# A change to a kernel

A Trainium2 kernel in raw Bass. Each change is traced through the code before it is run; then its result is given, and at the end why.

## The inputs

From the reference program:

~~~python
kernel_name = 'mk_flamingo_gated_d2_seqx_r8_3686c6'
~~~

The reference program's inputs, by name, type and shape:

~~~text
x: float32 [8, 56, 128]
ctx_1024: float32 [8, 1500, 128]
g_xattn: float32 [2]
g_ffn: float32 [2]
L0_ffn_gamma_x: float32 [128]
L0_ffn_gamma_slot: float32 [128]
L0_ffn_slot_embeds: float32 [8, 64, 128]
L0_ffn_w1: float32 [128, 512]
L0_ffn_w2: float32 [512, 128]
L1_xattn_W: float32 [128, 256]
L1_xattn_b: float32 [128]
L1_ffn_W1: float32 [8, 128, 512]
L1_ffn_b1: float32 [8, 512]
L1_ffn_W2: float32 [8, 512, 128]
L1_ffn_b2: float32 [8, 128]
L1_ffn_gate_w: float32 [128, 8]
L1_ffn_gate_b: float32 [8]
L1_ffn_temperature: float32 []
~~~

## The kernel

This version passes the check below. Parts that the changes do not touch are left out, as marked.

~~~python
from contextlib import ExitStack
import concourse.bass as bass
from concourse import mybir
F32 = mybir.dt.float32
BF16 = mybir.dt.bfloat16
F16 = mybir.dt.float16
I32 = mybir.dt.int32
ALU = mybir.AluOpType
ACT = mybir.ActivationFunctionType
AX = mybir.AxisListType
P = 128
LN_EPS = 1e-5
RMS_EPS = 1e-12
# ... lines 14 to 16 left out
def gated_stack(nc, x, ctx_in, g_xattn, g_ffn, gamma_x, gamma_slot, slot_embeds, w1, w2, Wc, bc,
                eW1, eb1, eW2, eb2, gate_w, gate_b, temperature, out):
    B, S, D = x.shape
    L = ctx_in.shape[1]
    LPB = P // B
    C = LPB - 1
    N = L // C
    R = N + 1
    STEPS = S + C - 1
    TT = B // 2
    SP = P // 2
    NS, NT, _ = slot_embeds.shape
    SLOTS = NS * NT
    KS = SLOTS // P
    HID = w1.shape[1]
    Q = HID // P
    E = eW1.shape[0]
# ... lines 34 to 38 left out
    THIRDS = 3
    TC = C // THIRDS
    TN = TC * N
# ... lines 42 to 45 left out
    TP = SP + S
# ... lines 47 to 53 left out
    SPANS = [(DG * n, DG * n + DG) for n in range(STEPS // DG - 1)] + [(STEPS - DG, STEPS - 2), (STEPS - 2, STEPS)]
    NSP = len(SPANS)
    SMALL_AT = 2
    SLOTS_AT = 7
    EXIT = 16384.0
    TIE = 2.0 ** -60
# ... lines 60 to 68 stand in the diff
    LAST_BANKS = (6, 7, 0, 1)
    START_WARM = 16
    with ExitStack() as stack:
        def sb(name, shape, dt=F32):
            return stack.enter_context(nc.sbuf_tensor(name, shape, dt))
        def sem(name):
            return stack.enter_context(nc.semaphore(name))
        ctx_n = sb("ctx_n", [P, B * C, D])
        region_x = sb("region_x", [P, B * L])
        squares = region_x[:, 0:4 * TC * D].rearrange("p (r h c d) -> p r h c d", r=2, h=2, d=D)
# ... lines 79 to 99 left out
        NHR = 2 * HG
        h_s = region_x[:, 0:NHR * HID].rearrange("p (r f) -> p r f", r=NHR)
        y_t = region_d[:, 6144:6144 + Q * B * SP].rearrange("p (q n) -> p q n", q=Q)
        z_s = region_d[:, 8192:8192 + HID]
# ... lines 104 to 107 left out
        x_s = sb("x_s", [P, TT, D])
        xn_s = sb("xn_s", [P, TT, D])
        xt_s = sb("xt_s", [P, B * SP])
# ... lines 111 to 117 left out
        mv = sb("mv", [P, TT, 2])
        eps = sb("eps", [P, 1])
        tab_s = sb("tab_s", [P, 1])
        vr = sb("vr", [P, 2, TT])
        den = sb("den", [P, TT])
        fac = sb("fac", [P, TT])
        ident = sb("ident", [P, P])
        ones = sb("ones", [P, P])
        aa_n = sb("aa_n", [P, P])
        junk_v = sb("junk_v", [P, 2, D])
# ... lines 128 to 138 left out
        keys = sb("keys", [P, STEPS + 1])
        lane_sel = sb("lane_sel", [P, B])
        keys_x = sb("keys_x", [P, B, S + 1])
# ... lines 142 to 149 stand in the diff
        tgf = sb("tgf", [P, 2])
        tgr = sb("tgr", [P, TT])
        gam_x = sb("gam_x", [P, 1])
        gam_s = sb("gam_s", [P, 1])
        se_n = sb("se_n", [P, KS, D])
        se_sq = sb("se_sq", [P, KS])
        se_r = sb("se_r", [P, KS])
        se_t = sb("se_t", [P, SLOTS])
        w1_s = sb("w1_s", [P, HID])
        w2_s = sb("w2_s", [P, Q, D])
        wc_n = sb("wc_n", [P, 2, D])
        wc_t = sb("wc_t", [P, 2, D])
        bc_s = sb("bc_s", [1, D])
        b1_n = sb("b1_n", [E * Q, P])
        b12_t = sb("b12_t", [P, E * Q + E])
        b1_t, b2_t = b12_t[:, 0:E * Q], b12_t[:, E * Q:E * Q + E]
# ... lines 166 to 188 left out
        ps = stack.enter_context(nc.psum_tensor("ps", [P, 8, 512], F32))
# ... lines 190 to 199 left out
        var_up = sem("var_up")
        root_up = sem("root_up")
        dve_c = sem("dve_c")
        xn_up = sem("xn_up")
        xt_ps = sem("xt_ps")
        xt_up = sem("xt_up")
# ... lines 206 to 208 left out
        small_up = sem("small_up")
# ... lines 210 to 221 left out
        exit_up = sem("exit_up")
# ... lines 223 to 225 left out
        scaled_i_up = sem("scaled_i_up")
        below_up = sem("below_up")
        keys_up = sem("keys_up")
        keys_a = sem("keys_a")
        keys_z = sem("keys_z")
# ... lines 231 to 237 stand in the diff
        ld_ps = sem("ld_ps")
        ld_sub = sem("ld_sub")
        ld_exp = sem("ld_exp")
# ... lines 241 to 250 left out
        z_up = sem("z_up")
        y_ps = sem("y_ps")
        y_up = sem("y_up")
        hy_used = sem("hy_used")
        f0_ps = sem("f0_ps")
        f0_used = sem("f0_used")
        xa_ps = sem("xa_ps")
# ... lines 258 to 280 left out
        g_in = sem("g_in")
# ... lines 282 to 284 left out
        def bank(i):
            return ps[:, i, :]
# ... lines 287 to 306 left out
        CT_BANKS, PROD_BANKS, TURN_BANKS = (0, 1, 2), (3, 4), (5, 6)
# ... lines 308 to 317 left out
        def _(sp):
# ... lines 319 to 333 left out
            sp.dma_start(gx_b[:, :], g_xattn.unsqueeze(0).to_broadcast([P, 2])).then_inc(g_in, 16)
            sp.dma_start(gf_b[:, :], g_ffn.unsqueeze(0).to_broadcast([P, 2])).then_inc(g_in, 16)
# ... lines 336 to 345 left out
            ):
                sp.dma_start(dst, src).then_inc(small_in, 16)
# ... lines 348 to 350 left out
            sp.wait_ge(exit_ps, NSP)
# ... lines 352 to 355 left out
            for e in range(E):
                sp.dma_start(wt_b[:, e, :], wt_rows[e:e + 1, :].to_broadcast([P, B * S])).then_inc(wt_in[e], 16)
            for t in range(0, TT, 2):
                sp.wait_ge(fin_up, t + 2)
                for h in range(2):
                    sp.dma_start(out[2 * t + h:2 * t + 4:2, :, :].rearrange("t s d -> s t d"),
                                 x_s[SP * h:SP * h + S, t:t + 2, :]).then_inc(out_done, 16)
            sp.wait_ge(out_done, 16 * TT)
        @block.gpsimd
        def _(pool):
            g = nc.gpsimd
            g.memset(eps[:, :], LN_EPS).then_inc(consts, 1)
            g.memset(ident[:, :], 0.0).then_inc(consts, 1)
            g.memset(ones[:, :], 1.0).then_inc(consts, 1)
# ... lines 370 to 389 left out
            for u in range(UN):
# ... lines 391 to 399 left out
                g.tensor_tensor(squares[0:N, u % 2, :, :, :], rows, rows, ALU.mult).then_inc(sq_up, 1)
            pool.wait_ge(dist_ps, ND)
            g.memset(mask[0:N, :, :, S:SP], 0.0).then_inc(pads2, 1)
            pool.wait_ge(exp_ps, 2 * TT)
            g.memset(disp_e[:, :, :, S:SP], 0.0).then_inc(pads2, 1)
            pool.wait_ge(hy_used, B * KS)
            pool.wait_ge(f0_used, TT)
            g.memset(acc_t.rearrange("p (b s) -> p b s", b=B)[:, :, S:SP], 0.0).then_inc(pads2, 1)
            pool.wait_ge(hy_used, B * KS)
            g.memset(ht_s[:, (E - 1) % 2, :, :].rearrange("p q (b s) -> p (q b) s", b=B)[:, :, S:SP], 0.0).then_inc(pads2, 1)
# ... lines 410 to 433 stand in the diff
                act.wait_ge(ctx_ps, i + 1)
                if i >= RINGC:
                    act.wait_ge(prod_ps, u - RINGC // 2 + 1)
                a.activation(ctx_t[:, i % RINGC, :], bank(CT_BANKS[i % 3])[:, 0:TN], ACT.Copy,
                             accum_out=csum_g[:, 2 * q + h, t:t + 1]).then_inc(ctx_up, 1)
            def rows_out(u):
# ... lines 440 to 445 left out
                a.activation(rows_s[:, u % 2, :], bank(PROD_BANKS[u % 2])[:, 0:TN], ACT.Identity,
                             bias=bb_n[:, q:q + 1]).then_inc(rows_up, 1)
            def distances(n, at):
# ... lines 449 to 451 left out
                a.activation(rows, spread(at, s1 - s0), ACT.Relu).then_inc(relu_up, 1)
                act.wait_ge(relu_up, n + 1)
                a.activation(rows, rows, ACT.Sqrt).then_inc(dist_up, 1)
            for u in range(UN + 1):
# ... lines 456 to 458 left out
                if u == 0:
                    act.wait_ge(xt_ps, TT)
                    a.activation(xt_s[:, :], bank(7), ACT.Copy, scale=-2.0).then_inc(xt_up, 2)
# ... lines 462 to 467 left out
            for n in range(WEIGH_LAG + NSP):
                if EARLY <= n < ND:
                    distances(n, n % 3)
                if 0 <= n - SIGN_LAG < NSP:
# ... lines 472 to 475 left out
                    a.activation(rows, rows, ACT.Sign, bias=tiny[:, 0:1]).then_inc(sign_up, 1)
                if 0 <= n - EXIT_LAG < NSP:
# ... lines 478 to 480 left out
                    a.activation(up_r[:, ring(s0):ring(s0) + s1 - s0, :], spread(Z_BANKS[m % 2], s1 - s0),
                                 ACT.Sign).then_inc(exit_up, 1)
                if 0 <= n - WEIGH_LAG < NSP:
# ... lines 484 to 486 left out
                    if m == 0:
                        act.wait_ge(aa_pool, UN)
                    a.activation(move_w[:, s0:s1, 1:R], spread(W_BANKS[m % 2], s1 - s0),
# ... lines 490 to 496 stand in the diff
                    for k in range(KS):
                        a.activation(se_t[:, k * D:(k + 1) * D], se_n[:, k, :], ACT.Square,
                                     accum_out=se_sq[:, k:k + 1]).then_inc(se_sum, 1)
                    act.wait_ge(se_sum, KS)
                    a.activation(se_r[:, :], se_sq[:, :], ACT.Sqrt, scale=1.0 / D).then_inc(se_root, 1)
            act.wait_ge(se_inv, 1)
            for k in range(KS):
# ... lines 504 to 517 stand in the diff
                if c >= 2:
# ... lines 519 to 528 stand in the diff
            xw_out(0)
            xw_out(1)
            tokens_out(2, 2, gam_x[:, 0:1])
            tokens_out(2, 3, gam_x[:, 0:1])
            def combine_exp(t):
                act.wait_ge(lc_max, t + 1)
                a.activation(comb_e[:, t, :], bank(1 + t), ACT.Exp, bias=c_nmax[:, t:t + 1],
# ... lines 536 to 538 left out
            for k in range(KS):
# ... lines 540 to 545 left out
            for t in range(TT):
                act.wait_ge(disp_ps, t + 1)
                a.activation(disp_t[:, t, :], bank(XT_BANKS[2][t]), ACT.Copy).then_inc(disp_up, 1)
            a.activation(tab_s[:, :], eps[:, :], ACT.Gelu)
            act.wait_ge(d_inv_up, 1)
            for n in range(B * KS):
                t, h, k = slot_tile(n)
                act.wait_ge(h_ps, n + 1)
                if n >= NHR:
# ... lines 555 to 565 stand in the diff
                    act.wait_ge(gd_up, 1)
                    a.activation(gtan[:, :], gdiff[:, :], ACT.Tanh, scale=0.5).then_inc(ge_up, 1)
                act.wait_ge(eh_ps, n + 1)
                if e >= 2 and q == 0:
                    act.wait_ge(eo_ps, e - 1)
                a.activation(tokens(ht_s[:, e % 2, q, :]), bank(hidden_bank(n))[:, 0:B * S].rearrange("p (b s) -> p b s", b=B),
                             ACT.Gelu, bias=b1_t[:, n:n + 1]).then_inc(eh_up, 1)
        @block.tensor
        def _(pe):
            T = nc.tensor
            pe.wait_ge(consts, 4)
            def keep_warm(times, free_bank=7):
# ... lines 578 to 585 stand in the diff
                i = 2 * u + h
                if h == 0:
                    pe.wait_ge(ctx_part[u], 64)
                if i >= 3:
                    pe.wait_ge(ctx_up, i - 2)
                for c in range(TC):
                    last = T.transpose(bank(CT_BANKS[i % 3])[:, c * N:(c + 1) * N], ctx_v[0:N, 2 * q + h, TC * t + c, :],
                                       ident[0:N, 0:N])
                last.then_inc(ctx_ps, 1)
            def products(u):
# ... lines 596 to 598 left out
                pe.wait_ge(xt_up, 2)
                for h in range(2):
# ... lines 601 to 603 left out
                    last = T.matmul(bank(PROD_BANKS[u % 2])[SP * h:SP * h + SP, 0:TN], xt_s[:, SP * b:SP * b + SP],
                                    ctx_t[:, i % RINGC, :], start=True, stop=True)
                last.then_inc(prod_ps, 1)
            def turned(u):
                pe.wait_ge(rows_up, u + 1)
                for k, (c0, c1) in enumerate(TURNED):
                    if u >= 1:
                        pe.wait_ge(prod_up, 2 * (u - 1) + k + 1)
                    for c in range(c0, c1):
                        last = T.transpose(bank(TURN_BANKS[k])[0:N, (c - c0) * TP:(c - c0 + 1) * TP],
                                           rows_s[0:TP, u % 2, c * N:(c + 1) * N], ident[0:TP, 0:TP])
                    last.then_inc(turned_ps, 1)
            def weights_by_feature():
# ... lines 617 to 621 left out
                T.transpose(bank(7)[:, 2 * D + E * Q:2 * D + E * Q + E], b2_s[:, :], ident[0:E, 0:E]).then_inc(small_ps, 1)
            def slots_by_feature():
                pe.wait_ge(se_up, KS)
                pe.wait_ge(prod_up, 2 * UN)
                for k in range(KS):
                    last = T.transpose(bank(5)[:, k * P:(k + 1) * P], se_n[:, k, :], ident[:, :])
                last.then_inc(small_ps, 1)
            def step_rows(n, at):
                s0, s1 = DSPANS[n]
                pe.wait_ge(prod_up, min(2 * UN, 2 * PAIRS * (n + 1)))
                for s in range(s0, s1):
                    last = T.transpose(bank(at)[:, (s - s0) * N:(s - s0 + 1) * N], prod[0:N, :, s],
                                       ident[0:N, 0:N])
                last.then_inc(dist_ps, 1)
# ... lines 636 to 653 left out
            def exits(m):
                s0, s1 = SPANS[m]
                at = slice(ring(s0), ring(s0) + s1 - s0)
                pe.wait_ge(wave_r, s1)
                if m >= 2:
                    pe.wait_ge(exit_up, m - 1)
                T.matmul(spread(Z_BANKS[m % 2], s1 - s0), neg_i[:, :], least(s0, s1), start=True, stop=False)
                T.matmul(spread(Z_BANKS[m % 2], s1 - s0), ident[:, :], cost[:, s0 + 1:s1 + 1, 0:N], start=False, stop=False)
                pe.wait_ge(sign_up, m + 1)
                T.matmul(spread(Z_BANKS[m % 2], s1 - s0), scaled_i[:, 1, :], side_r[:, at, :],
                         start=False, stop=True).then_inc(exit_ps, 1)
            def weighed(m):
# ... lines 666 to 672 stand in the diff
                         start=True, stop=False)
                T.matmul(spread(W_BANKS[m % 2], s1 - s0), scaled_i[:, 3, :], side_r[:, at, :], start=False, stop=False)
# ... lines 675 to 681 stand in the diff
                        pe.wait_ge(relu_up, n - 2)
                    step_rows(n, n % 3)
                if n == SMALL_AT:
                    weights_by_feature()
                if 0 <= n - EXIT_LAG < NSP:
                    exits(n - EXIT_LAG)
# ... lines 688 to 698 stand in the diff
            for dst in (keys_u, keys_b):
                T.matmul(dst[0:N, :, 0:KEYS_A], ones[:, 0:N], keys_x[:, :, 0:KEYS_A],
                         start=True, stop=True).then_inc(kb_ps, 1)
            keep_warm(MASK_WARM)
            def aligned(t, h, c):
                return T.matmul(ps[SP * h:SP * h + SP, 1 + t, 0:D], mask[0:N, c, 2 * t + h, :],
# ... lines 705 to 711 left out
            for t in range(TT):
                for c in range(C - TAIL_C, C):
                    for h in range(2):
                        last = aligned(t, h, c)
                        if c == C - 1:
                            last.then_inc(exp_ps, 1)
            pe.wait_ge(w12_in, 32)
            def xw_product(t):
                pe.wait_ge(xt_up, 2 + t + 1)
                T.matmul(bank(1 + t), xt_s[:, t * P:(t + 1) * P], w1_s[:, :], start=True, stop=True).then_inc(xw_ps, 1)
            keep_warm(NORM_WARM[0])
# ... lines 723 to 725 left out
                if h == 0:
                    xw_product(0)
                    xw_product(1)
# ... lines 729 to 735 stand in the diff
            for k in range(KS):
                T.matmul(bank(XT_BANKS[2][k])[:, 0:B * S], se_t[:, k * P:(k + 1) * P], tokens(xt_s[:, :]),
                         start=True, stop=True).then_inc(ld_ps, 1)
# ... lines 739 to 742 left out
            pe.wait_ge(ld_exp, KS)
            pe.wait_ge(pads2, 7)
            for t in range(TT):
                for k in range(KS):
                    last = T.transpose(bank(XT_BANKS[2][t])[:, k * P:(k + 1) * P],
                                       disp_e[:, k, 2 * t:2 * t + 2, :].rearrange("p h s -> p (h s)"), ident[:, :])
                last.then_inc(disp_ps, 1)
            def combine_turned(k):
                pe.wait_ge(lc_exp, TT)
                for t in range(TT):
                    last = T.transpose(bank(1 + k)[:, t * P:(t + 1) * P], comb_e[:, t, k * P:(k + 1) * P], ident[:, :])
                last.then_inc(comb_ps, 1)
            def hidden(n):
# ... lines 756 to 762 left out
                T.matmul(bank(H_BANKS[n % 4]), disp_t[SP * h:SP * h + S, t, k * P:(k + 1) * P],
                         xw_s[SP * h:SP * h + S, t, :], start=True, stop=True).then_inc(h_ps, 1)
            def combined(n):
# ... lines 766 to 769 left out
                if k == 0 and h == 0 and t >= 2:
                    pe.wait_ge(z_up, t - 1)
                at = SP * (2 * t + h)
                last = T.matmul(ps[SP * h:SP * h + SP, SUM_BANKS[t % 2], :], comb_t[:, k, at:at + SP], h_s[:, n % NHR, :],
                                start=(k == 0), stop=(k == KS - 1))
                last.then_inc(hy_used, 1)
            pe.wait_ge(xw_up, TT)
            def by_hidden(t):
                pe.wait_ge(z_up, t + 1)
# ... lines 779 to 784 stand in the diff
                pe.wait_ge(y_up, t + 1)
# ... lines 786 to 791 stand in the diff
            for h in range(2):
                combine_turned(2 * h)
                if h == 0:
# ... lines 795 to 800 left out
            for g in range(1, B * KS // HG):
# ... lines 802 to 805 left out
                if g % 2 == 0:
                    by_hidden(g // 2 - 1)
                elif g >= 3:
# ... lines 809 to 841 stand in the diff
                if h == 0:
                    pe.wait_ge(ew1_in, 16)
                    pe.wait_ge(f0_used, TT)
                for q in range(Q):
                    last = T.matmul(bank(q)[:, h * TT * S:(h + 1) * TT * S], ew1_s[:, 0, q * P:(q + 1) * P],
                                    tokens(xt_s[:, :])[:, h * TT:(h + 1) * TT, :], start=True, stop=True)
                    if h == 1:
                        last.then_inc(eh_ps, 1)
# ... lines 850 to 856 stand in the diff
                    n = e * Q + q
                    pe.wait_ge(eh_up, n - 2)
                    T.matmul(bank(hidden_bank(n))[:, 0:B * S], ew1_s[:, e, q * P:(q + 1) * P], tokens(xt_s[:, :]),
                             start=True, stop=True).then_inc(eh_ps, 1)
            def expert_out(e):
# ... lines 862 to 865 left out
                for q in range(Q):
                    pe.wait_ge(eh_up, Q * e + q + 1)
                    last = T.matmul(bank(4 + e % 2)[:, 0:B * S], ew2_s[:, e, q, :], tokens(ht_s[:, e % 2, q, :]),
                                    start=(q == 0), stop=(q == Q - 1))
                last.then_inc(eo_ps, 1)
            def last_out(t):
                e = E - 1
                pe.wait_ge(eh_up, Q * E)
                pe.wait_ge(pads2, 9)
                for q in range(Q):
                    last = T.matmul(bank(LAST_BANKS[t])[:, 0:D], ht_s[:, e % 2, q, t * P:(t + 1) * P], ew2_s[:, e, q, :],
                                    start=(q == 0), stop=(q == Q - 1))
                last.then_inc(fin_ps, 1)
            def sums_turned():
                pe.wait_ge(pads2, 9)
                pe.wait_ge(acc_up, E - 1)
                for t in range(TT):
                    last = T.transpose(bank(3)[:, t * P:(t + 1) * P], acc_t[:, t * P:(t + 1) * P], ident[:, :])
                last.then_inc(sums_ps, 1)
            def weights_by_expert():
                pe.wait_ge(wt_up, 1)
                for t in range(TT):
                    last = T.transpose(bank(7)[0:E, t * P:(t + 1) * P], wt[:, t, :], ident[:, :])
                last.then_inc(wtt_ps, 1)
            def gate_logits():
                for t in range(TT):
                    dst = bank(6)[:, t * E:(t + 1) * E]
                    last = T.matmul(dst, xt_s[:, t * P:(t + 1) * P], gw_s[:, :], start=True, stop=True)
                last.then_inc(g_ps, 1)
# ... lines 895 to 907 left out
        def _(dve):
            v = nc.vector
            done = [0]
            def link(ins):
                done[0] += 1
                ins.then_inc(dve_c, 1)
                dve.wait_ge(dve_c, done[0])
# ... lines 915 to 941 stand in the diff
            link(v.tensor_copy(lane_f[:, :], lane_m[:, :]))
            link(v.tensor_scalar(hop[:, :], lane_f[:, :], 0.0, float(HOP), ALU.is_gt, ALU.mult))
            mark(v.memset(cost[:, 0, :], INF))
            link(v.tensor_scalar(key4[:, :], key_row[:, :], float(PATH), None, ALU.add))
            link(v.tensor_scalar(lane0[:, :], lane_f[:, :], 1.0, -INF, ALU.is_equal, ALU.mult))
            link(v.tensor_scalar(cost[:, 0, 0:1], lane0[:, :], INF, None, ALU.add))
# ... lines 948 to 957 stand in the diff
                    dve.wait_ge(bb_up, t - 1)
                v.tensor_tensor_reduce(junk_v[:, t % 2, :], xn_s[:, t, :], xn_s[:, t, :], 1.0, 0.0,
                                       ALU.mult, ALU.add, bb_n[:, t:t + 1]).then_inc(bb_up, 1)
            def add_squares(u):
                t, q = unit(u)
                dve.wait_ge(sq_up, u + 1)
                v.tensor_reduce(aa_v[0:N, 2 * q:2 * q + 2, 1 + TC * t:1 + TC * t + TC], squares[0:N, u % 2, :, :, :],
                                AX.X, ALU.add).then_inc(aa_pool, 1)
            def by_batch(k, count):
                base = bank(TURN_BANKS[k])[0:N, 0:1]
                return bass.AP(tensor=base.tensor, offset=base.offset,
                               ap=[list(base.ap[0]), [SP, 2], [TP, count], [1, S]])
            def store_products(u):
                t, q = unit(u)
                dve.wait_ge(aa_pool, u + 1)
                for k, (c0, c1) in enumerate(TURNED):
                    dve.wait_ge(turned_ps, 2 * u + k + 1)
                    at = 1 + TC * t + c0
                    v.tensor_tensor(diagonal(q, TC * t + c0, TC * t + c1),
                                    by_batch(k, c1 - c0),
                                    aa_v[0:N, 2 * q:2 * q + 2, at:at + c1 - c0, None].to_broadcast([N, 2, c1 - c0, S]),
                                    ALU.add).then_inc(prod_up, 1)
            def slot_scales():
                dve.wait_ge(se_root, 1)
                link(v.tensor_scalar(se_r[:, :], se_r[:, :], RMS_EPS / D ** 0.5, None, ALU.max))
                v.reciprocal(se_r[:, :], se_r[:, :]).then_inc(se_inv, 1)
# ... lines 984 to 988 left out
            def side(s):
                v.tensor_tensor(side_r[:, ring(s), :], cost[:, s, 1:R], cost[:, s, 0:N],
                                ALU.subtract).then_inc(gap_up, 1)
            def wave_step(s):
# ... lines 993 to 1002 left out
                v.tensor_tensor_scan(cost[:, s + 1, 1:R], least(s, s + 1)[:, 0, :], cost[:, s + 1, 1:R],
                                     cost[:, s + 1, 0:1], ALU.min, ALU.add).then_inc(wave_r, 1)
                ring_free(s)
                side(s)
            dve.wait_ge(dve_c, done[0])
# ... lines 1008 to 1016 left out
            v.tensor_copy(move_w[:, :, 0:1], hop[:, None, 0:1].to_broadcast([P, STEPS, 1])).then_inc(own_side, 1)
# ... lines 1018 to 1022 left out
            for s in range(STEPS - 1, -1, -1):
# ... lines 1024 to 1026 left out
                v.tensor_scalar(below[:, i % 2, 1:R], key4[:, :], keys[:, s + 1:s + 2], float(PATH),
                                ALU.is_lt, ALU.mult).then_inc(below_up, 1)
                if i == 0:
                    slot_scales()
                for n in range(NSP):
# ... lines 1032 to 1034 left out
                v.tensor_tensor_reduce(hit[:, i % 2, :], below[:, i % 2, :], move_w[:, s, :], 1.0, 0.0,
                                       ALU.add, ALU.max, keys[:, s:s + 1]).then_inc(keys_up, 1)
            dve.wait_ge(keys_up, STEPS + 1)
            v.tensor_tensor(keys_x[:, :, 0:KEYS_A], keys[:, None, 0:KEYS_A].to_broadcast([P, B, KEYS_A]),
                            lane_sel[:, :, None].to_broadcast([P, B, KEYS_A]), ALU.mult).then_inc(keys_z, 1)
            dve.wait_ge(pads2, 6)
            dve.wait_ge(kb_ps, 2)
            for c in range(C):
# ... lines 1043 to 1051 stand in the diff
            for h in range(2):
                for t in (2 * h, 2 * h + 1):
# ... lines 1054 to 1061 stand in the diff
            combine_max(0)
            combine_max(1)
            for k in range(KS):
                dve.wait_ge(ld_ps, k + 1)
                logits = bank(XT_BANKS[2][k])[:, 0:B * S].rearrange("p (b s) -> p b s", b=B)
                link(v.reduce_max(d_max[:, k, :], logits, AX.X))
                v.tensor_tensor(disp_e[:, k, :, 0:S], logits, d_max[:, k, :, None].to_broadcast([P, B, S]),
                                ALU.subtract).then_inc(ld_sub, 1)
            combine_max(2)
            combine_max(3)
            for k in range(KS):
                dve.wait_ge(ld_exp, k + 1)
                mark(v.tensor_reduce(d_sum[:, k, :], disp_e[:, k, :, 0:S], AX.X, ALU.add))
            dve.wait_ge(dve_c, done[0])
            v.reciprocal(d_inv[:, :, :], d_sum[:, :, :]).then_inc(d_inv_up, 1)
            for k in range(KS):
# ... lines 1078 to 1080 left out
            link(v.reciprocal(c_inv[:, :], c_sum[:, :]))
            link(v.tensor_scalar(tgr[:, :], c_inv[:, :], tgf[:, 0:1], None, ALU.mult))
            def add_soft(t):
                dve.wait_ge(f0_ps, t + 1)
# ... lines 1085 to 1116 stand in the diff
            link(v.tensor_scalar(gates[:, :, :], gates[:, :, :], rtemp[:, 0:1], None, ALU.mult))
            for t in range(TT):
                mark(v.max(top[:, t, :], gates[:, t, :]))
            dve.wait_ge(dve_c, done[0])
            v.tensor_tensor(gdiff[:, :], top[:, :, 1], top[:, :, 0], ALU.subtract).then_inc(gd_up, 1)
            for t in range(TT):
                mark(v.max_index(top_i[:, t, :], top[:, t, :], gates[:, t, :]))
            dve.wait_ge(dve_c, done[0])
            mark(v.tensor_copy(top_f[:, :, :], top_i[:, :, 0:2]))
            dve.wait_ge(ge_up, 1)
            for j, half in ((0, -0.5), (1, 0.5)):
                mark(v.tensor_scalar(wgt[:, j, :], gtan[:, :], half, 0.5, ALU.mult, ALU.add))
            dve.wait_ge(dve_c, done[0])
            for t in range(TT):
                for j, dst in ((0, wt1), (1, wt2)):
                    mark(v.tensor_scalar(dst[:, t, :], e_iota[:, :], top_f[:, t, j:j + 1], wgt[:, j, t:t + 1],
                                         ALU.is_equal, ALU.mult))
            dve.wait_ge(dve_c, done[0])
            v.tensor_tensor(wt[:, :, :], wt1[:, :, :], wt2[:, :, :], ALU.add).then_inc(wt_up, 1)
            dve.wait_ge(wtt_ps, 1)
            v.tensor_copy(wt_t[:, :], bank(7)[0:E, :]).then_inc(wtt_up, 1)
            def weigh_part(e, dst, b0, b1):
                v.scalar_tensor_tensor(dst.rearrange("p (b s) -> p b s", b=B)[:, b0:b1, 0:S],
                                       bank(4 + e % 2)[:, b0 * S:b1 * S].rearrange("p (b s) -> p b s", s=S),
# ... lines 1141 to 1147 stand in the diff
                if e >= 3:
                    dve.wait_ge(acc_up, e - 2)
                weigh_part(e, acc_t if e == 0 else part_t[:, e % 2, :], 0, B)
                if e >= 1:
# ... lines 1152 to 1154 left out
                    v.tensor_tensor(tokens(acc_t), tokens(acc_t), tokens(part_t[:, e % 2, :]), ALU.add).then_inc(acc_up, 1)
            dve.wait_ge(wt_in[E - 1], 16)
            dve.wait_ge(acc_up, E - 2)
            v.scalar_tensor_tensor(tokens(acc_t), wt_b[:, E - 1, :].rearrange("p (b s) -> p b s", b=B), b2_t[:, E - 1:E],
                                   tokens(acc_t), ALU.mult, ALU.add).then_inc(acc_up, 1)
            mark(v.tensor_scalar(wt_g[:, :], wt[:, :, E - 1], tgf[:, 1:2], None, ALU.mult))
            dve.wait_ge(sums_ps, 1)
            x_all = x_s[:, :, :].rearrange("p t d -> p (t d)")
            mark(v.scalar_tensor_tensor(x_all, bank(3), tgf[:, 1:2], x_all, ALU.mult, ALU.add))
            dve.wait_ge(dve_c, done[0])
            for t in range(TT):
                dve.wait_ge(fin_ps, t + 1)
                v.scalar_tensor_tensor(x_s[:, t, :], bank(LAST_BANKS[t])[:, 0:D], wt_g[:, t:t + 1],
                                       x_s[:, t, :], ALU.mult, ALU.add).then_inc(fin_up, 1)
# ... lines 1169 to 1189 left out
~~~

## The check

Each version is built for the chip and then run in the instruction-level simulator with its race detector on. The run must end, and the outputs must be finite and agree with the reference within bounds. A version can fail by a data race, a semaphore race, a deadlock, NaN or inf, wrong values, a read of memory that it has not written, or a refusal by the build. The simulator fills memory that was never written with NaN and refuses most reads of bytes that still belong to an earlier tile.

## Change 1, to the kernel above

~~~diff
--- before.py
+++ after.py
@@ -60,9 +60,11 @@
     RING = 6
     KEYS_A = 14
     WARM_AT = 8
-    KEYS_WARM, MASK_WARM, NORM_WARM = 20, 7, (1, 2, 2)
+    KEYS_WARM, MASK_WARM, NORM_WARM = 20, 7, (1, 2, 4)
     TAIL_C = 4
-    XT_BANKS = {2: (5, 6, 7, 0), 3: (0, 1, 2, 3), 4: (4, 5, 6, 7)}
+    XT_BANKS = {2: (5, 6, 7, 0)}
+    RAW_BANK, XA_BANK, XT_BANK = 5, 6, 7
+    EARLY_T = 3
     H_BANKS = (5, 6, 7, 0)
     SUM_BANKS = (1, 4)
     HG = 4
@@ -142,8 +144,9 @@
         nrow4 = sb("nrow4", [P, C])
         row4b = sb("row4b", [P, C])
         csum_g = sb("csum_g", [P, B, THIRDS])
-        csum = sb("csum", [P, B])
-        csum_b = sb("csum_b", [P, B, SP])
+        means_s = sb("means_s", [P, TT, D])
+        center = sb("center", [P, P])
+        shift = sb("shift", [P, TT])
         gx_b = sb("gx_b", [P, 2])
         gf_b = sb("gf_b", [P, 2])
         tgx = sb("tgx", [P, 2])
@@ -231,7 +234,11 @@
         kb_ps = sem("kb_ps")
         mask_up = sem("mask_up")
         exp_ps = sem("exp_ps")
-        csum_up = sem("csum_up")
+        means_ps = sem("means_ps")
+        means_up = sem("means_up")
+        shift_up = sem("shift_up")
+        xn_last = sem("xn_last")
+        y_side = sem("y_side")
         tg_up = sem("tg_up")
         xw_ps = sem("xw_ps")
         xw_up = sem("xw_up")
@@ -410,24 +417,28 @@
         @block.scalar
         def _(act):
             a = nc.scalar
-            def roots(n, h):
-                pair = slice(2 * h, 2 * h + 2)
-                act.wait_ge(var_up, 4 * (n - 1) + 2 * h + 2)
+            def roots(n, t0, t1):
+                tiles = slice(t0, t1)
+                act.wait_ge(var_up, 4 * (n - 1) + t1)
                 if n == 2:
-                    a.activation(vr[:, 0, pair], mv[:, pair, 1], ACT.Sqrt)
-                a.activation(vr[:, 1, pair], mv[:, pair, 1], ACT.Sqrt, bias=eps[:, 0:1]).then_inc(root_up, 1)
+                    a.activation(vr[:, 0, tiles], mv[:, tiles, 1], ACT.Sqrt)
+                a.activation(vr[:, 1, tiles], mv[:, tiles, 1], ACT.Sqrt, bias=eps[:, 0:1]).then_inc(root_up, 1)
             def tokens_out(n, t, scale=1.0):
                 act.wait_ge(xt_ps, TT * (n - 1) + t + 1)
-                a.activation(xt_s[:, t * P:(t + 1) * P], bank(XT_BANKS[n][t])[:, 0:P], ACT.Copy,
-                             scale=scale).then_inc(xt_up, 1)
+                if n == 2:
+                    at = bank(XT_BANKS[n][t])[:, 0:P]
+                else:
+                    at = bank(RAW_BANK if n == 3 else XT_BANK)[:, t * P:(t + 1) * P]
+                a.activation(xt_s[:, t * P:(t + 1) * P], at, ACT.Copy, scale=scale).then_inc(xt_up, 1)
             act.wait_ge(consts, 4)
             for i, scale in enumerate((1.0, TIE, EXIT, -1.0)):
                 a.activation(scaled_i[:, i, :], ident[:, :], ACT.Copy, scale=scale).then_inc(scaled_i_up, 1)
             a.activation(neg_i[:, :], ident[:, :], ACT.Copy, scale=-1.0).then_inc(scaled_i_up, 1)
+            a.activation(center[:, :], ident[:, :], ACT.Copy, bias=-1.0 / D).then_inc(scaled_i_up, 1)
             act.wait_ge(consts, CONSTS)
             a.activation(ramp[:, :], key_row[:, :], ACT.Copy).then_inc(scaled_i_up, 1)
-            roots(1, 0)
-            roots(1, 1)
+            roots(1, 0, 2)
+            roots(1, 2, 4)
             def context_out(u, h):
                 t, q = unit(u)
                 i = 2 * u + h
@@ -490,7 +501,8 @@
                                  ACT.Copy, bias=-EXIT).then_inc(weigh_up, 1)
                 if n == SMALL_AT:
                     act.wait_ge(small_ps, 1)
-                    a.activation(wc_t[:, :, :].rearrange("p h d -> p (h d)"), bank(7)[:, 0:2 * D], ACT.Copy).then_inc(small_up, 1)
+                    a.activation(wc_t[:, 0, :], bank(7)[:, 0:D], ACT.Copy).then_inc(small_up, 1)
+                    a.activation(wc_t[:, 1, :], bank(7)[:, D:2 * D], ACT.Copy, scale=1.0 / L).then_inc(small_up, 1)
                     a.activation(b12_t[:, :], bank(7)[:, 2 * D:2 * D + E * Q + E], ACT.Copy).then_inc(small_up, 1)
                 if n == SLOTS_AT:
                     act.wait_ge(se_in, 16)
@@ -504,14 +516,20 @@
                 a.activation(se_n[:, k, :], se_n[:, k, :], ACT.Copy, scale=se_r[:, k:k + 1]).then_inc(se_up, 1)
             act.wait_ge(small_ps, 2)
             a.activation(se_t[:, :], bank(5), ACT.Copy, scale=gam_s[:, 0:1]).then_inc(small_up, 1)
+            act.wait_ge(g_in, 32)
+            a.activation(tgx[:, :], gx_b[:, :], ACT.Tanh).then_inc(tg_up, 1)
+            a.activation(tgf[:, :], gf_b[:, :], ACT.Tanh).then_inc(tg_up, 1)
+            act.wait_ge(tg_up, 1)
+            act.wait_ge(means_ps, 1)
+            a.activation(wc_t[:, 0, :], bank(3)[:, 0:D], ACT.Copy, scale=tgx[:, 1:2]).then_inc(means_up, 1)
+            act.wait_ge(means_ps, 1 + TT)
+            a.activation(means_s[:, :, :].rearrange("p t d -> p (t d)"), bank(4), ACT.Copy,
+                         scale=tgx[:, 1:2]).then_inc(means_up, 1)
             act.wait_ge(keys_up, STEPS - KEYS_A + 1)
             for b in range(B):
                 last = a.activation(keys_x[:, b, KEYS_A:S + 1], keys[:, KEYS_A:S + 1], ACT.Copy,
                                     scale=lane_sel[:, b:b + 1])
             last.then_inc(keys_a, 1)
-            act.wait_ge(g_in, 32)
-            a.activation(tgx[:, :], gx_b[:, :], ACT.Tanh).then_inc(tg_up, 1)
-            a.activation(tgf[:, :], gf_b[:, :], ACT.Tanh).then_inc(tg_up, 1)
             act.wait_ge(pads2, 6)
             act.wait_ge(kb_ps, 1)
             for c in range(C):
@@ -519,10 +537,10 @@
                     act.wait_ge(mask_up, c - 1)
                 a.activation(under[0:N, c % 2, :, :], keys_u[0:N, :, 1:S + 1], ACT.Relu,
                              bias=nrow4[0:N, c:c + 1]).then_inc(under_up, 1)
-            roots(2, 0)
+            roots(2, 0, 2)
             tokens_out(2, 0, gam_x[:, 0:1])
             tokens_out(2, 1, gam_x[:, 0:1])
-            roots(2, 1)
+            roots(2, 2, 4)
             def xw_out(t):
                 act.wait_ge(xw_ps, t + 1)
                 a.activation(xw_s[:, t, :], bank(1 + t), ACT.Copy).then_inc(xw_up, 1)
@@ -555,11 +573,27 @@
                     act.wait_ge(hy_used, n - NHR + 1)
                 a.activation(h_s[:, n % NHR, :], bank(H_BANKS[n % 4]), ACT.Gelu,
                              scale=d_inv[:, k, 2 * t + h:2 * t + h + 1]).then_inc(h_up, 1)
-            for n in (3, 4):
-                for h in range(2):
-                    roots(n, h)
-                    tokens_out(n, 2 * h)
-                    tokens_out(n, 2 * h + 1)
+            roots(3, 0, EARLY_T)
+            for t in range(EARLY_T):
+                tokens_out(3, t)
+            act.wait_ge(y_ps, TT + 1)
+            a.activation(y_t[:, Q // 2:Q, (TT - 1) * P:TT * P], bank(2)[:, Q // 2 * P:Q * P].rearrange("p (q n) -> p q n", n=P),
+                         ACT.Copy).then_inc(y_side, 1)
+            tokens_out(3, EARLY_T)
+            roots(3, EARLY_T, TT)
+            def normalised(t):
+                act.wait_ge(shift_up, t // 2 + 1)
+                a.activation(xn_s[:, t, :], x_s[:, t, :], ACT.Identity, scale=fac[:, t:t + 1],
+                             bias=shift[:, t:t + 1]).then_inc(xn_up, 1)
+            roots(4, 0, 2)
+            normalised(0)
+            normalised(1)
+            tokens_out(4, 0)
+            tokens_out(4, 1)
+            roots(4, 2, 4)
+            normalised(2)
+            tokens_out(4, 2)
+            tokens_out(4, 3)
             for n in range(E * Q):
                 e, q = divmod(n, Q)
                 if n == Q:
@@ -578,8 +612,13 @@
                 for _ in range(times):
                     T.matmul(bank(free_bank)[:, 0:P], ones[:, :], ident[:, :], start=True, stop=True)
             def transpose_tokens(n, t):
-                pe.wait_ge(xn_up, TT * (n - 1) + t + 1)
-                to, at = (7, t * P) if n == 1 else (XT_BANKS[n][t], 0)
+                if n < 4:
+                    pe.wait_ge(xn_up, TT * (n - 1) + t + 1)
+                elif t < TT - 1:
+                    pe.wait_ge(xn_up, TT * 2 + t + 1)
+                else:
+                    pe.wait_ge(xn_last, 1)
+                to, at = (XT_BANKS[n][t], 0) if n == 2 else (XT_BANK, t * P)
                 T.transpose(bank(to)[:, at:at + P], xn_s[:, t, :], ident[:, :]).then_inc(xt_ps, 1)
             def transpose_ctx(u, h):
                 t, q = unit(u)
@@ -666,7 +705,7 @@
                 s0, s1 = SPANS[m]
                 at = slice(ring(s0), ring(s0) + s1 - s0)
                 if m == 0:
-                    pe.wait_ge(small_up, 2)
+                    pe.wait_ge(small_up, 3)
                 if m >= 2:
                     pe.wait_ge(weigh_up, m - 1)
                 T.matmul(spread(W_BANKS[m % 2], s1 - s0), scaled_i[:, 0, :], ramp[:, None, :].to_broadcast([P, s1 - s0, N]),
@@ -675,7 +714,7 @@
                 pe.wait_ge(exit_up, m + 1)
                 T.matmul(spread(W_BANKS[m % 2], s1 - s0), scaled_i[:, 2, :], up_r[:, at, :],
                          start=False, stop=True).then_inc(weigh_ps, 1)
-            pe.wait_ge(scaled_i_up, 6)
+            pe.wait_ge(scaled_i_up, 7)
             for n in range(WEIGH_LAG + NSP):
                 if EARLY <= n < ND:
                     if n >= EARLY + 3:
@@ -688,11 +727,19 @@
                 if 0 <= n - WEIGH_LAG < NSP:
                     weighed(n - WEIGH_LAG)
             slots_by_feature()
+            pe.wait_ge(exit_up, NSP)
+            T.matmul(bank(3)[:, 0:D], center[:, :], wc_t[:, 0, :], start=True, stop=True).then_inc(means_ps, 1)
+            for t in range(TT):
+                dst = bank(4)[:, t * D:(t + 1) * D]
+                for i in range(THIRDS):
+                    T.matmul(dst, csum_g[:, 2 * t:2 * t + 2, i:i + 1].to_broadcast([P, 2, SP]), wc_t[:, 1, :],
+                             start=(i == 0), stop=False)
+                T.matmul(dst, ones[0:1, :], bc_s[0:1, :], start=False, stop=True).then_inc(means_ps, 1)
             pe.wait_ge(relu_up, ND)
             pe.wait_ge(keys_a, 1)
             for dst in (keys_u, keys_b):
                 T.matmul(dst[0:N, :, KEYS_A:S + 1], ones[:, 0:N], keys_x[:, :, KEYS_A:S + 1], start=True, stop=True)
-            pe.wait_ge(small_up, 3)
+            pe.wait_ge(small_up, 4)
             pe.wait_ge(keys_up, STEPS - WARM_AT)
             keep_warm(KEYS_WARM)
             pe.wait_ge(keys_z, 1)
@@ -729,7 +776,7 @@
             def combine_logits(t):
                 pe.wait_ge(xw_up, t + 1)
                 T.matmul(bank(1 + t), xt_s[:, t * P:(t + 1) * P], se_t[:, :], start=True, stop=True).then_inc(lc_ps, 1)
-            pe.wait_ge(small_up, 3)
+            pe.wait_ge(small_up, 4)
             combine_logits(0)
             combine_logits(1)
             pe.wait_ge(xt_up, 2 + TT)
@@ -779,6 +826,9 @@
                 if t >= 1:
                     pe.wait_ge(y_up, t)
                 for q in range(Q):
+                    if t == TT - 1 and q == Q // 2:
+                        last.then_inc(y_ps, 1)
+                        pe.wait_ge(z_up, TT + 1)
                     last = T.transpose(bank(2)[:, q * P:(q + 1) * P], z_s[:, q * P:(q + 1) * P], ident[:, :])
                 last.then_inc(y_ps, 1)
             def second_layer(t):
@@ -786,6 +836,8 @@
                 if t >= 1:
                     pe.wait_ge(f0_used, t)
                 for q in range(Q):
+                    if t == TT - 1 and q == Q // 2:
+                        pe.wait_ge(y_side, 1)
                     last = T.matmul(bank(3)[:, 0:D], y_t[:, q, t * P:(t + 1) * P], w2_s[:, q, :],
                                     start=(q == 0), stop=(q == Q - 1))
                 last.then_inc(f0_ps, 1)
@@ -809,33 +861,26 @@
                     second_layer(g // 2 - 1)
             combined(B * KS - 2)
             combined(B * KS - 1)
-            def mean_and_bias(t):
-                dst = bank(4 + t)[:, 0:D]
-                T.matmul(dst, csum_b[:, 2 * t:2 * t + 2, :].rearrange("p h s -> p (h s)"), wc_t[:, 1, :],
-                         start=True, stop=False)
-                T.matmul(dst, ones[0:1, :], bc_s[0:1, :], start=False, stop=False)
+            def tokens_turned(t):
+                pe.wait_ge(f0_used, t + 1)
+                T.transpose(bank(RAW_BANK)[:, t * P:(t + 1) * P], x_s[:, t, :], ident[:, :]).then_inc(xt_ps, 1)
             def token_part(t):
+                if t == 0:
+                    pe.wait_ge(means_up, 1)
                 pe.wait_ge(xt_up, 2 + TT + t + 1)
-                T.matmul(bank(4 + t)[:, 0:D], xt_s[:, t * P:(t + 1) * P], wc_t[:, 0, :],
-                         start=False, stop=True).then_inc(xa_ps, 1)
-            pe.wait_ge(small_up, 2)
-            pe.wait_ge(csum_up, 1)
-            mean_and_bias(1)
+                T.matmul(bank(XA_BANK)[:, t * D:(t + 1) * D], xt_s[:, t * P:(t + 1) * P], wc_t[:, 0, :],
+                         start=True, stop=True).then_inc(xa_ps, 1)
+            for t in range(EARLY_T):
+                tokens_turned(t)
             by_hidden(TT - 1)
-            mean_and_bias(0)
-            transpose_tokens(3, 0)
-            transpose_tokens(3, 1)
-            second_layer(TT - 1)
             token_part(0)
             token_part(1)
-            mean_and_bias(2)
-            mean_and_bias(3)
+            second_layer(TT - 1)
+            token_part(2)
             keep_warm(NORM_WARM[1], 0)
-            transpose_tokens(3, 2)
-            transpose_tokens(3, 3)
+            tokens_turned(EARLY_T)
             keep_warm(NORM_WARM[1], 0)
-            token_part(2)
-            token_part(3)
+            token_part(EARLY_T)
             keep_warm(NORM_WARM[2], 0)
             def first_hidden(h):
                 pe.wait_ge(xt_up, 2 + 2 * TT + 2 * h + 2)
@@ -850,7 +895,7 @@
             for h in range(2):
                 transpose_tokens(4, 2 * h)
                 transpose_tokens(4, 2 * h + 1)
-                keep_warm(NORM_WARM[2], 4 * h)
+                keep_warm(NORM_WARM[1], 4 * h)
                 first_hidden(h)
             def expert_hidden(e):
                 for q in range(Q):
@@ -915,27 +960,26 @@
             def mark(ins):
                 done[0] += 1
                 ins.then_inc(dve_c, 1)
-            def variances(h):
-                pair = (2 * h, 2 * h + 1)
+            def variances(t0, t1):
                 dve.wait_ge(dve_c, done[0])
-                for t in pair:
+                for t in range(t0, t1):
                     mark(v.bn_stats(stats[:, t, :], x_s[:, t, :]))
                 dve.wait_ge(dve_c, done[0])
-                for t in pair:
+                for t in range(t0, t1):
                     v.bn_aggr(mv[:, t, :], stats[:, t, :]).then_inc(var_up, 1)
-            def normalise(n, h):
-                pair = slice(2 * h, 2 * h + 2)
+            def factors(n, h, t0, t1):
+                tiles = slice(t0, t1)
                 dve.wait_ge(root_up, 2 * (n - 1) + h + 1)
-                dve.wait_ge(var_up, 4 * (n - 1) + 2 * h + 2)
+                dve.wait_ge(var_up, 4 * (n - 1) + t1)
                 if n == 2:
-                    link(v.scalar_tensor_tensor(den[:, pair], vr[:, 1, pair], RMS_EPS / D ** 0.5, vr[:, 0, pair],
+                    link(v.scalar_tensor_tensor(den[:, tiles], vr[:, 1, tiles], RMS_EPS / D ** 0.5, vr[:, 0, tiles],
                                                 ALU.mult, ALU.max))
-                    link(v.reciprocal(fac[:, pair], den[:, pair]))
+                    link(v.reciprocal(fac[:, tiles], den[:, tiles]))
                 else:
-                    link(v.reciprocal(fac[:, pair], vr[:, 1, pair]))
-                for t in (2 * h, 2 * h + 1):
-                    v.tensor_scalar(xn_s[:, t, :], x_s[:, t, :], mv[:, t, 0:1], fac[:, t:t + 1],
-                                    ALU.subtract, ALU.mult).then_inc(xn_up, 1)
+                    link(v.reciprocal(fac[:, tiles], vr[:, 1, tiles]))
+            def normalise(t, up):
+                v.tensor_scalar(xn_s[:, t, :], x_s[:, t, :], mv[:, t, 0:1], fac[:, t:t + 1],
+                                ALU.subtract, ALU.mult).then_inc(up, 1)
             v.memset(x_s[:, :, :], 0.0).then_inc(zeroed, 1)
             dve.wait_ge(consts, CONSTS)
             link(v.tensor_scalar(lane_m[:, :], lane_i[:, :], LPB - 1, None, ALU.bitwise_and))
@@ -948,10 +992,12 @@
             v.tensor_scalar(keys[:, STEPS:STEPS + 1], lane_f[:, :], 0.0, float(LAST_KEY),
                             ALU.is_gt, ALU.mult).then_inc(keys_up, 1)
             dve.wait_ge(x_in, 32)
-            variances(0)
-            variances(1)
-            normalise(1, 0)
-            normalise(1, 1)
+            variances(0, 2)
+            variances(2, 4)
+            for h in range(2):
+                factors(1, h, 2 * h, 2 * h + 2)
+                normalise(2 * h, xn_up)
+                normalise(2 * h + 1, xn_up)
             for t in range(TT):
                 dve.wait_ge(xn_up, t + 1)
                 if t >= 2:
@@ -1043,9 +1089,6 @@
                 dve.wait_ge(under_up, c + 1)
                 v.scalar_tensor_tensor(mask[0:N, c, :, 0:S], keys_b[0:N, :, 0:S], row4b[0:N, c:c + 1],
                                        under[0:N, c % 2, :, :], ALU.is_lt, ALU.min).then_inc(mask_up, 1)
-            link(v.tensor_reduce(csum[:, :], csum_g[:, :, :], AX.X, ALU.add))
-            link(v.tensor_scalar(csum[:, :], csum[:, :], 1.0 / L, None, ALU.mult))
-            v.tensor_copy(csum_b[:, :, :], csum[:, :, None].to_broadcast([P, B, SP])).then_inc(csum_up, 1)
             link(v.tensor_copy(rtemp[:, :], temp_s[:, :]))
             link(v.reciprocal(rtemp[:, :], rtemp[:, :]))
             dve.wait_ge(tg_up, 2)
@@ -1054,8 +1097,10 @@
                     dve.wait_ge(exp_ps, 2 * t + 2)
                     mark(v.scalar_tensor_tensor(x_s[:, t, :], bank(1 + t)[:, 0:D], tgx[:, 0:1], x_s[:, t, :],
                                                 ALU.mult, ALU.add))
-                variances(h)
-                normalise(2, h)
+                variances(2 * h, 2 * h + 2)
+                factors(2, h, 2 * h, 2 * h + 2)
+                normalise(2 * h, xn_up)
+                normalise(2 * h + 1, xn_up)
             def combine_max(t):
                 dve.wait_ge(lc_ps, t + 1)
                 v.tensor_reduce(c_nmax[:, t:t + 1], bank(1 + t), AX.X, ALU.max, negate=True).then_inc(lc_max, 1)
@@ -1085,32 +1130,51 @@
                 v.scalar_tensor_tensor(x_s[:, t, :], bank(3)[:, 0:D], tgr[:, t:t + 1], x_s[:, t, :],
                                        ALU.mult, ALU.add).then_inc(f0_used, 1)
                 dve.wait_ge(f0_used, t + 1)
-            for t in range(TT):
+            def with_means(t):
+                mark(v.tensor_tensor(xn_s[:, t, :], x_s[:, t, :], means_s[:, t, :], ALU.add))
+            def add_attended(t):
+                dve.wait_ge(xa_ps, t + 1)
+                dve.wait_ge(dve_c, done[0])
+                mark(v.scalar_tensor_tensor(x_s[:, t, :], bank(XA_BANK)[:, t * D:(t + 1) * D], fac[:, t:t + 1], xn_s[:, t, :],
+                                            ALU.mult, ALU.add))
+            def shifts(h):
+                pair = slice(2 * h, 2 * h + 2)
+                v.scalar_tensor_tensor(shift[:, pair], mv[:, pair, 0], -1.0, fac[:, pair],
+                                       ALU.mult, ALU.mult).then_inc(shift_up, 1)
+            dve.wait_ge(means_up, 2)
+            for t in range(TT - 1):
                 dve.wait_ge(hy_used, 2 * KS * (t + 1))
                 v.tensor_copy(z_s, bank(SUM_BANKS[t % 2])).then_inc(z_up, 1)
-                if t == TT - 1:
-                    normalise(3, 0)
                 dve.wait_ge(y_ps, t + 1)
                 v.tensor_copy(y_t[:, :, t * P:(t + 1) * P],
                               bank(2).rearrange("p (q n) -> p q n", q=Q)).then_inc(y_up, 1)
-                if t < TT - 1:
-                    add_soft(t)
-                if t == 1:
-                    variances(0)
-            def add_attended(h):
-                for t in (2 * h, 2 * h + 1):
-                    dve.wait_ge(xa_ps, t + 1)
-                    mark(v.scalar_tensor_tensor(x_s[:, t, :], bank(4 + t)[:, 0:D], tgx[:, 1:2], x_s[:, t, :],
-                                                ALU.mult, ALU.add))
-            add_soft(TT - 1)
-            variances(1)
+                add_soft(t)
+                variances(t, t + 1)
+                with_means(t)
+            t = TT - 1
+            half = HID // 2
+            dve.wait_ge(hy_used, 2 * KS * TT)
+            v.tensor_copy(z_s[:, 0:half], bank(SUM_BANKS[t % 2])[:, 0:half]).then_inc(z_up, 1)
+            v.tensor_copy(z_s[:, half:HID], bank(SUM_BANKS[t % 2])[:, half:HID]).then_inc(z_up, 1)
+            factors(3, 0, 0, EARLY_T)
+            dve.wait_ge(y_ps, TT)
+            v.tensor_copy(y_t[:, 0:Q // 2, t * P:(t + 1) * P],
+                          bank(2)[:, 0:half].rearrange("p (q n) -> p q n", n=P)).then_inc(y_up, 1)
             add_attended(0)
-            normalise(3, 1)
-            variances(0)
-            normalise(4, 0)
             add_attended(1)
-            variances(1)
-            normalise(4, 1)
+            add_soft(t)
+            variances(t, t + 1)
+            variances(0, 2)
+            add_attended(2)
+            with_means(t)
+            factors(3, 1, EARLY_T, TT)
+            add_attended(t)
+            factors(4, 0, 0, 2)
+            shifts(0)
+            variances(2, 4)
+            factors(4, 1, 2, 4)
+            shifts(1)
+            normalise(t, xn_last)
             dve.wait_ge(g_ps, 1)
             link(v.tensor_tensor(gates[:, :, :], bank(6)[:, 0:TT * E].rearrange("p (t e) -> p t e", e=E),
                                  gb_b[:, None, :].to_broadcast([P, TT, E]), ALU.add))
@@ -1141,7 +1205,7 @@
                                        b2_t[:, e:e + 1],
                                        wt_b[:, e, b0 * S:b1 * S].rearrange("p (b s) -> p b s", s=S),
                                        ALU.add, ALU.mult).then_inc(eo_up, 1)
-            dve.wait_ge(small_up, 2)
+            dve.wait_ge(small_up, 3)
             for e in range(E - 1):
                 dve.wait_ge(eo_ps, e + 1)
                 dve.wait_ge(wt_in[e], 16)
~~~

### Trace

**1. The diff, in order.**
- Constants: `XT_BANKS` keeps only n=2. New `RAW_BANK` 5, `XA_BANK` 6, `XT_BANK` 7, `EARLY_T` 3.
- Buffers: `csum` and `csum_b` go. `means_s`, `center`, `shift` arrive.
- Semaphores: `csum_up` goes. `means_ps`, `means_up`, `shift_up`, `xn_last`, `y_side` arrive.
- ACT: `roots` takes a range, `tokens_out` reads shared banks, `center` is written, the `wc_t` copy is split, tanh moves earlier, means are evacuated, and the tail is rewritten with `normalised`.
- PE: `small_up` and `scaled_i_up` counts rise by one. Means matmuls go to banks 3 and 4, `by_hidden` and `second_layer` are split for the last tile, raw tokens are turned, and `token_part` targets bank 6.
- DVE: `variances` and `factors` take ranges, `normalise` takes one tile, and the attended tail is rewritten.

**2. Sizes.** `bank(4)` fills `means_s` [P, TT, D] and `mean_and_bias` used 128 partitions. With TT=4, D=128: B=8, SP=64, HID=512, Q=4. `B * KS // HG` is 8, so g runs 1 to 7. `by_hidden` 0, 1, 2 fall at g=2, 4, 6 and `second_layer` 0, 1, 2 at g=3, 5, 7. SBUF change: `csum` and `csum_b` free 32+2048 bytes; `means_s`, `center`, `shift` add 2048+512+16. Growth is 496 bytes.

**3. Counts.** `small_up` now runs: `wc_t` half 0 gives 1, half 1 gives 2, `b12_t` gives 3, `se_t` gives 4. The waits become 3, 4, 4 and, on DVE, 3. `scaled_i_up` gains `center`, hence 7. These agree.

**4. Means.** Is `wc_t[:, 0, :]` overwritten while PE reads it? ACT waits `means_ps` 1, raised by that matmul, and `tg_up` 1 covers `tgx`. PE waits `exit_up` NSP, an ACT increment later than every `csum_g` accumulation. Banks 3 and 4 are reused by `aligned` (banks 1 to 4). PE waits `keys_a` 1 first, raised by ACT after both evacuations on a strict FIFO queue. The stationary operand [P, 2, SP] with a zero last step keeps the partition in dim 0; the old flattened form is gone, and whether the builder takes the 3-D form is not shown. Arithmetic: (I − 1/D)·Wc removes the row mean, and `fac` is applied in `add_attended`. `xn_s` = x + tgx·(mean + bias) supplies the rest. The 1/L factor sits in `wc_t` half 1. The algebra matches.

**5. Variance and root counts.** Round 3 gives `var_up` 9, 10, 11 in the loop, and 12 for t=3. `roots(3, 0, 3)` waits 11 and raises `root_up` to 5. `roots(3, 3, 4)` waits 12 and raises 6. `variances(0, 2)` gives 13, 14 and overwrites `mv[:, 0:2]`; ACT's earlier read is covered because `factors(3, 0, ...)` waited `root_up` 5. `roots(4, 0, 2)` waits 14 and raises 7. `variances(2, 4)` overwrites `mv[:, 3]` after `factors(3, 1, ...)` waited `root_up` 6. `roots(4, 2, 4)` waits 16 and raises 8. All four `factors` waits (5, 6, 7, 8) match.

**6. `shift`, `fac`, `xn_s`.** ACT's `normalised(0)` waits `shift_up` 1, after the linked reciprocal; `normalised(2)` waits 2. `fac[:, 0:2]` is not rewritten after that. `xn_up` is 8 from DVE after round 2, then ACT makes 9, 10, 11. PE waits 9, 10, 11, then `xn_last`. ACT's increments follow `shift_up`, hence every DVE increment, so no wait can be met by the wrong one.

**7. Deadlock?** PE order is `tokens_turned` 0 to 2 (`f0_used` 1 to 3), `by_hidden(3)`, `token_part` 0 and 1, `second_layer(3)`, `token_part(2)`, `tokens_turned(3)`. DVE raises `z_up` to 4 and 5, copies y, uses `xa_ps` 1 and 2, then `add_soft(3)`. ACT copies tokens 0 to 2, waits `y_ps` 5, raises `y_side`, then handles token 3. Each wait has its producer ahead of it, so no cycle appears.

**8. Bank 2 in the last `by_hidden`.** PE writes q=0, 1, raises `y_ps` to 4, then runs `pe.wait_ge(z_up, TT + 1)`, which is 5, and writes q=2, 3 into columns 256 to 511 of the same bank. DVE runs `dve.wait_ge(y_ps, TT)` and reads `bank(2)[:, 0:half]`. Does `z_up` 5 hold PE until that read is over? No. `z_up` 5 comes from the second `z_s` copy, which DVE issues before the `y_ps` wait. Nothing orders PE's q=2, 3 writes against DVE's read. Bytes are disjoint, but the 2 KiB bank and all four quadrants are common. The Trainium skill's PSUM page states that two engines on one bank and quadrant at once raise `PSUM_COLLISION`, disjoint columns included.

**9. ACT against DVE on bank 2.** ACT waits `y_ps` 5 and reads `bank(2)[:, Q // 2 * P:Q * P]`. DVE's half-read has no edge to it: `y_up` is not waited by ACT. The same PSUM page counts a read against a read as a collision too. This is a second unordered pair.

**10. Bank 5.** `tokens_turned(0)` raises `xt_ps` to 9, and ACT's `tokens_out(3, 0)` may then read columns 0 to 127. PE goes on to `tokens_turned(1)` into columns 128 to 255 with only `f0_used` 2, already met. Before the change, each tile had its own bank, (0, 1, 2, 3). For t=3, PE has waited `xt_up` through `token_part(2)`, so that tile is ordered.

**11. Banks 6 and 7.** `token_part(0)` raises `xa_ps` 1 and DVE reads bank 6. `token_part(1)` writes bank 6 waiting only for ACT's `xt_up`. In bank 7, `transpose_tokens(4, 0)` releases `tokens_out(4, 0)` while `transpose_tokens(4, 1)` needs only `xn_up` 10. ACT can meet that before its read of tile 0. Between pairs, `first_hidden(0)` waits `xt_up` 12, which does order tiles 0 and 1 before tile 2. Tile 3 waits only `xn_last`, so it can meet ACT's read of tile 2.

**12. Other hazards of the split.** `y_t` halves are covered: `y_side` guards q=2, and `y_up` belongs to the untouched start of `second_layer`. `xt_s` rewrites for n=4 follow `token_part` reads through `xt_ps`. `x_s` tiles are rewritten only after `xa_ps`, later than their transposes on PE's in-order matmul stream.

**13. Weighing.** Values, counts and progress close. What remains open is same-bank access by different engines without an edge in banks 2, 5, 6 and 7, where the printed old lines gave each token tile its own bank. The strongest case is bank 2, with PE write against DVE read and DVE read against ACT read. The bytes never overlap, so a detector that compares bytes only would let the version through. The forecast is a PSUM bank conflict reported as a data race; the 3-D stationary operand is a lesser build risk.

Verdict before the run: it fails with a data race (chance of passing: 42 in 100).

### Result

The version was refused by the build.

~~~text
AssertionError: matmul: the stationary operand (lhsT) lowers to [[24, 128], [3, 2], [0, 64]], which must be a [K, M] pattern with exactly one free dimension (got 3 dims including the partition dim); slice or rearrange lhsT so its free dims merge (the compiler back end: "RHS AP can only have one free dimension")
  line 1251, in kernel: gated_stack(nc, *args, out)
  line 607, in gated_stack: @block.tensor
  line 735, in _: T.matmul(dst, csum_g[:, 2 * t:2 * t + 2, i:i + 1].to_broadcast([P, 2, SP]), wc_t[:, 1, :],
~~~

## Trying a fix

Step 4 of the trace left this open: it said that whether the builder takes the 3-D form is not shown. The message answers it. `csum_g[:, 2 * t:2 * t + 2, i:i + 1].to_broadcast([P, 2, SP])` lowers to [3, 2] and [0, 64] after the partition entry [24, 128], and those two free dims cannot merge. A repair has to supply one free dim: one batch per matmul, into its own half of the partitions.

~~~diff
--- before.py
+++ after.py
@@ -731,9 +731,11 @@
             T.matmul(bank(3)[:, 0:D], center[:, :], wc_t[:, 0, :], start=True, stop=True).then_inc(means_ps, 1)
             for t in range(TT):
-                dst = bank(4)[:, t * D:(t + 1) * D]
-                for i in range(THIRDS):
-                    T.matmul(dst, csum_g[:, 2 * t:2 * t + 2, i:i + 1].to_broadcast([P, 2, SP]), wc_t[:, 1, :],
-                             start=(i == 0), stop=False)
-                T.matmul(dst, ones[0:1, :], bc_s[0:1, :], start=False, stop=True).then_inc(means_ps, 1)
+                for h in range(2):
+                    dst = ps[SP * h:SP * h + SP, 4, t * D:(t + 1) * D]
+                    for i in range(THIRDS):
+                        T.matmul(dst, csum_g[:, 2 * t + h, i:i + 1].to_broadcast([P, SP]), wc_t[:, 1, :],
+                                 start=(i == 0), stop=False)
+                    last = T.matmul(dst, ones[0:1, 0:SP], bc_s[0:1, :], start=False, stop=True)
+                last.then_inc(means_ps, 1)
             pe.wait_ge(relu_up, ND)
             pe.wait_ge(keys_a, 1)
~~~

Each stationary operand from `csum_g` now has one free dim, [0, 64], and each half is a closed accumulation group in its own two quadrants. Only the second half's last matmul raises `means_ps`, so the wait for 1 + TT still holds. The new risk is the 1 x 64 bias operand at partition 64. The same-bank accesses of steps 8 to 11 remain, on disjoint bytes, and the build refusal may have hidden a race there. Passing is somewhat more likely than not. Chance of passing: 64 in 100.

The patched version failed with a data race.

~~~text
PsumBankConflict: PSUM bank conflict (core 0): Activation READ(ps) and the earlier PE WRITE(ps) both use PSUM bank 5, partitions 0-31, and nothing orders them: the earlier instruction is PE instruction #716 and engine Activation is only synchronized with PE instructions through #714. Two engines may not access one 2048-byte PSUM bank within the same 32-partition quadrant at the same time, reads included and whether or not their bytes overlap (here partitions 0-127 on PE and 0-127 on Activation): the bank is one single-ported RAM per partition and the hardware does not arbitrate. On trn2 the NEFF runs to completion and NRT reports TRAINIUM_NC_ERROR_TYPE_PSUM_COLLISION (NRT_EXEC_COMPLETED_WITH_ERR, code 1004), a colliding read can return corrupted data and a colliding Activation or DVE write is mostly dropped; measured for every pairing of a PE write, an Activation read or write and a DVE read or write in one block, clean across quadrants and across banks. Order the two with a semaphore wait, or put them on different banks. (neuron-cc's scheduler fences such pairs, in a pass concourse 
~~~

### A second try, on top of the first

The run shows that the refusal is gone and that a fault it hid now shows, the one of step 10. Bank 5 is read by Activation in `tokens_out(3, t)`, whose wait on `xt_ps` covers PE only through #714, while #716, likely a later `tokens_turned`, writes the same bank. `RAW_BANK`, set by the change, set it off. The printed slips of steps 8, 9 and 11 are the same: bank 2 split between PE, DVE and Activation, bank 6 between PE and DVE, bank 7 between PE and Activation. A repair has to supply order or separate banks. Waiting for the group of transposes orders banks 5 and 7 with semaphores already there. DVE's reads raise no semaphore that `token_part` could await directly, so the products, and the last tile's second half, take banks idle then.

~~~diff
--- before.py
+++ after.py
@@ -64,5 +64,5 @@
     TAIL_C = 4
     XT_BANKS = {2: (5, 6, 7, 0)}
-    RAW_BANK, XA_BANK, XT_BANK = 5, 6, 7
+    RAW_BANK, XA_BANKS, XT_BANK = 5, (6, 7, 4, 5), 7
     EARLY_T = 3
     H_BANKS = (5, 6, 7, 0)
@@ -425,5 +425,6 @@
                 a.activation(vr[:, 1, tiles], mv[:, tiles, 1], ACT.Sqrt, bias=eps[:, 0:1]).then_inc(root_up, 1)
             def tokens_out(n, t, scale=1.0):
-                act.wait_ge(xt_ps, TT * (n - 1) + t + 1)
+                ready = {2: t + 1, 3: max(t + 1, EARLY_T), 4: t // 2 * 2 + 2}[n]
+                act.wait_ge(xt_ps, TT * (n - 1) + ready)
                 if n == 2:
                     at = bank(XT_BANKS[n][t])[:, 0:P]
@@ -578,5 +579,5 @@
                 tokens_out(3, t)
             act.wait_ge(y_ps, TT + 1)
-            a.activation(y_t[:, Q // 2:Q, (TT - 1) * P:TT * P], bank(2)[:, Q // 2 * P:Q * P].rearrange("p (q n) -> p q n", n=P),
+            a.activation(y_t[:, Q // 2:Q, (TT - 1) * P:TT * P], bank(1)[:, Q // 2 * P:Q * P].rearrange("p (q n) -> p q n", n=P),
                          ACT.Copy).then_inc(y_side, 1)
             tokens_out(3, EARLY_T)
@@ -832,5 +833,6 @@
                         last.then_inc(y_ps, 1)
                         pe.wait_ge(z_up, TT + 1)
-                    last = T.transpose(bank(2)[:, q * P:(q + 1) * P], z_s[:, q * P:(q + 1) * P], ident[:, :])
+                    to = 1 if t == TT - 1 and q >= Q // 2 else 2
+                    last = T.transpose(bank(to)[:, q * P:(q + 1) * P], z_s[:, q * P:(q + 1) * P], ident[:, :])
                 last.then_inc(y_ps, 1)
             def second_layer(t):
@@ -871,5 +873,5 @@
                     pe.wait_ge(means_up, 1)
                 pe.wait_ge(xt_up, 2 + TT + t + 1)
-                T.matmul(bank(XA_BANK)[:, t * D:(t + 1) * D], xt_s[:, t * P:(t + 1) * P], wc_t[:, 0, :],
+                T.matmul(bank(XA_BANKS[t])[:, 0:D], xt_s[:, t * P:(t + 1) * P], wc_t[:, 0, :],
                          start=True, stop=True).then_inc(xa_ps, 1)
             for t in range(EARLY_T):
@@ -1138,5 +1140,5 @@
                 dve.wait_ge(xa_ps, t + 1)
                 dve.wait_ge(dve_c, done[0])
-                mark(v.scalar_tensor_tensor(x_s[:, t, :], bank(XA_BANK)[:, t * D:(t + 1) * D], fac[:, t:t + 1], xn_s[:, t, :],
+                mark(v.scalar_tensor_tensor(x_s[:, t, :], bank(XA_BANKS[t])[:, 0:D], fac[:, t:t + 1], xn_s[:, t, :],
                                             ALU.mult, ALU.add))
             def shifts(h):
~~~

`tokens_out` waits for `xt_ps` 11 and 12 in round 3, and 14 and 16 in round 4; none of those transposes needs a later Activation step. Bank 1 is free once `z_up` reaches 3, bank 4 once it reaches 5, bank 5 after `xt_up` 10, and bank 7 is reused only after `shift_up`. `first_hidden` waits for `xt_up` 12 before writing bank 1. The risk is a left-out use of a bank or another race later in the tail. Chance of passing: 75 in 100.

The patched version passed the check.

The run confirms the patched version as a whole on the check; it was not run on a chip. The patch cures both faults. Only bank 5 was reported, so the hunks for banks 2, 6 and 7 are not proven alone. `tokens_out` gives up reading a tile while PE turns the next; the products lose their shared bank. That banks 1, 4 and 5 are idle where the patch uses them rests partly on left-out lines; the run reported no conflict there. The first try misplaced its bias operand: `ones[0:1, 0:SP]` starts at partition 0, and only the output of the second half starts at partition 64. The second try is wrong that DVE's reads raise no semaphore that `token_part` could await: `mark` has `ins.then_inc(dve_c, 1)`. A counted wait on `dve_c`, or a new semaphore, was another place.

## Why change 1 failed

Here the two free dimensions would merge only if the outer step equals the inner step times its count. For the two-batch slice and its broadcast that is 0·64 = 0, against 3. The deciding rule, one free dimension for the stationary operand, comes from the first message. The kernel before the change copied the sums out to `csum_b` and passed `rearrange("p h s -> p (h s)")`, whose steps of 64 and 1 merge into one dimension of 128.

The second fault falls under the rule of the second message, which step 8 drew from the Trainium skill's PSUM page: two engines in one bank and quadrant need an order even where their bytes are disjoint. Before the change, `XT_BANKS[3]` and `XT_BANKS[4]` gave each token tile its own bank, so a transpose of one tile could not meet the read of another.

On a chip. The build refuses this version, so no program exists and nothing reaches a chip.

The trace in hindsight. Step 4 wrote that acceptance of the 3-D form "is not shown", and moved on after checking only that dim 0 held the partition. Step 13 then called it "a lesser build risk". Writing out the two steps shows that they cannot merge. The removed `rearrange("p h s -> p (h s)")` on a materialised copy was the hint. A build refusal also precedes any race, so the ranking in step 13 was backwards.

The same-bank reasoning of step 10 was borne out once the refusal was gone: the second run reported bank 5. The detector compares banks and quadrants, so step 13's thought that a byte comparison might let the version through does not apply. No run reported the pairs of steps 8, 9 and 11. By the printed waits they were unordered too, and the patched version separates or orders them. Step 13's remark that each token tile once had its own bank does not fit bank 2's y transposes, which already shared that bank.

To carry over. When a change feeds a matmul's stationary operand from a slice plus `to_broadcast` in place of a materialised copy, write out its [step, count] list and check that the free dimensions merge into one. Do this before ranking any race, because a build refusal comes first. Then, where data that had a bank each now share one, or one bank's work is split over engines, look for an order between any two accesses by different engines to that bank in the same 32-partition quadrant, reads against reads included.
